# A change to a kernel

A Trainium2 kernel in raw Bass. Each change is traced through the code before it is run; then its result is given, and at the end why.

## The inputs

From the reference program:

~~~python
kernel_name = 'mk_perceiver_d1_seqx_r2_05b1f0'
~~~

The reference program's inputs, by name, type and shape:

~~~text
x: float32 [32, 32, 512]
ctx_1024: float32 [32, 257, 512]
mask_1x1xSxS2_ik0: int32 [1, 1, 32, 257]
L0_xattn_W_q: float32 [512, 512]
L0_xattn_b_q: float32 [512]
L0_xattn_W_k: float32 [512, 512]
L0_xattn_b_k: float32 [512]
L0_xattn_W_v: float32 [512, 512]
L0_xattn_b_v: float32 [512]
L0_xattn_W_o: float32 [512, 512]
L0_xattn_b_o: float32 [512]
L0_attn_Wq: float32 [512, 512]
L0_attn_Wk: float32 [512, 512]
L0_attn_Wv: float32 [512, 512]
L0_attn_Wg: float32 [512, 512]
L0_attn_bg: float32 [512]
L0_attn_Wo: float32 [512, 512]
L0_attn_bo: float32 [512]
L0_attn_ln_gamma: float32 [512]
L0_attn_ln_beta: float32 [512]
L0_ffn_W1: float32 [2048, 512]
L0_ffn_b1: float32 [2048]
L0_ffn_W2: float32 [512, 2048]
L0_ffn_b2: float32 [512]
~~~

## The kernel

This version passes the check below. Parts that the changes do not touch are left out, as marked.

~~~python
from contextlib import ExitStack
import numpy as np
import concourse.bass as bass
from concourse import mybir
ALU = mybir.AluOpType
ACT = mybir.ActivationFunctionType
AX_X = mybir.AxisListType.X
F32 = mybir.dt.float32
F32R = mybir.dt.float32r
BF16 = mybir.dt.bfloat16
I32 = mybir.dt.int32
RADD = bass.bass_isa.ReduceOp.add
P = 128
B, S, D = 32, 32, 512
KEYS = 257
KPAD = KEYS + 1
H, DH = 16, 32
C = D // P
HG = P // DH
T = B * S // P
SPT = P // S
FF = 2048
FC = FF // P
SCALE = float(DH) ** -0.5
MASKED = -(2.0 ** 100)
ROUND = 1.5 * 2.0 ** 23
QB = 127.0
ATT_EPS, RET_EPS, QUANT_EPS = 1e-5, 1e-3, 1e-5
BIG = 3.0e38
BASE = 16512
def build_block(nc, x, ctx_t, last_t, mask, ident, decay,
                w_xq, w_xk, w_xv, w_xo, w_q, w_k, w_v, w_g, w_o, w_1, w_2,
                b_xq, b_xk, b_xv, b_xo, b_g, b_o, gamma, beta, b_1, b_2, last_values, out):
    with ExitStack() as stack:
        def sb(name, shape, dt, offset):
            return nc.alloc_sbuf_tensor_at(name, [P] + shape, dt, offset=BASE + offset)
        def pair(name, shape, offset):
            size = 4 * int(np.prod(shape))
            return [sb(f"{name}_{p}", shape, F32R, offset + size * i) for i, p in enumerate(("high", "low"))]
        def sem(name):
            return stack.enter_context(nc.semaphore(name))
        K = 1024
        X = sb("X", [T, D], F32, 0)
# ... lines 44 to 48 left out
        def vec(name, shape):
            nonlocal small_at
            t = sb(name, shape, F32, small_at)
            small_at += -(-4 * int(np.prod(shape)) // 32) * 32
            return t
        def norm_vectors(name, n):
            return vec(name + "_stats", [n, 6]), vec(name + "_moments", [n, 2]), vec(name + "_veps", [n]), vec(name + "_rstd", [n])
# ... lines 56 to 69 left out
        U = 51 * K
        assert small_at <= U
        R = U + 80 * K
        END = 229344 - BASE
        wk, wv = pair("wk", [C, D], U), pair("wv", [C, D], U + 16 * K)
        qT = [sb(f"qT{half}", [C, 512], F32, U + (32 + 16 * half) * K) for half in range(2)]
        OT = sb("OT", [C, B * S], F32, U + 64 * K)
# ... lines 77 to 95 left out
        raw = sb("raw", [C, KPAD], F32, at + 6208)
        v_last = [sb(f"v_last{i}", [C, DH], F32, at + 4160 + 512 * i) for i in range(2)]
        assert at + 6208 + 4128 + 1056 + 4 * KEYS <= END
        wxo = pair("wxo", [C, D], U + 48 * K)
        oT = pair("oT", [C, B * S], U)
        wt = {"q": pair("wq", [C, D], R), "k": pair("wk_", [C, D], U + 64 * K), "o": pair("wo", [C, D], U + 48 * K),
              "v": [sb("wv_high", [C, D], F32R, R + 16 * K), sb("wv_low", [C, D], F32R, U + 40 * K)],
              "g": [sb("wg_high", [C, D], F32R, R + 24 * K), sb("wg_low", [C, D], F32R, U + 32 * K)]}
        placed = {"v": sb("wv_whole", [C, D], F32, U + 40 * K), "g": sb("wg_whole", [C, D], F32, U + 32 * K)}
        dec = sb("dec", [HG, C, P], F32, R + 32 * K)
        row_b1 = sb("row_b1", [FF], F32, U)
        row_gamma, row_beta, row_bg, row_bo, row_b2 = (
            sb(f"row_{n}", [D], F32, R + 64 * K + 2 * K * m) for m, n in enumerate(("gamma", "beta", "bg", "bo", "b2")))
        tn, rT_sb = sb("tn", [D], F32, R + 40 * K), sb("rT_sb", [C, P], F32, R + 40 * K)
        tT = pair("tT", [C, P], R + 42 * K)
        q_sb, k_sb = sb("q_sb", [D], F32, R + 46 * K), sb("k_sb", [D], F32, U + 8 * K)
        tqT, tkT = sb("tqT", [C, P], F32, U + 10 * K), sb("tkT", [C, P], F32, U + 12 * K)
        gT = pair("gT", [C, P], U + 10 * K)
        v_sb, z_sb, th_sb = (sb(n, [D], F32, U + (14 + 2 * m) * K) for m, n in enumerate(("v_sb", "z_sb", "th_sb")))
        s_sb = sb("s_sb", [HG, C, P], F32, U + 20 * K)
        r_sb, y_sb = sb("r_sb", [D], F32, U + 28 * K), sb("y_sb", [D], F32, U + 30 * K)
        h_sb, hq = sb("h_sb", [FF], F32, R + 48 * K), sb("hq", [FF], BF16, R + 56 * K)
        hqT = sb("hqT", [FC, P], BF16, R + 60 * K)
        yq, yqT = sb("yq", [D], BF16, R + 74 * K), sb("yqT", [C, P], BF16, R + 75 * K)
        assert R + 76 * K <= END
        bank = [stack.enter_context(nc.psum_tensor(f"bank{i}", [P, 512], F32)) for i in range(8)]
        bank_b = {i: bank[i][:, :].bitcast(BF16) for i in (0, 5, 6)}
        x_landed, ident_landed, small_landed = (
            [sem(f"x{k}_landed") for k in range(T // 2)], sem("ident_landed"), sem("small_landed"))
# ... lines 125 to 148 left out
        t_projected, qkv_kept = sem("t_projected"), sem("qkv_kept")
# ... lines 150 to 152 left out
        rT_kept, r_turned = sem("rT_kept"), sem("r_turned")
# ... lines 154 to 159 left out
        y_turned, yT_kept = sem("y_turned"), sem("yT_kept")
# ... lines 161 to 165 left out
            sem("ffn_projected"), sem("ffn_biased"), sem("out_ready"), sem("stored"))
        block = stack.enter_context(nc.Block())
        def later(n):
            return not isinstance(n, int) or n >= 1
        def hold(dve, place, signal, value):
            dve.wait_ge(signal, value)
            dve.memset(carrier[:, place:place + 1], 0.0)
        def chunked(w):
            return w.rearrange("(c p) n -> p c n", p=P)
        def product(pe, to, left, right):
            for c in range(C):
                for i, j in ((0, 0), (0, 1), (1, 0)):
                    last = pe.matmul(to, left(i, c), right(j, c), start=(c == 0 and i + j == 0),
                                     stop=(c == C - 1 and i == 1))
            return last
        staged_weights = [(w_xq, wxq), (w_xk, wk), (w_xv, wv), (w_xo, wxo)] + [
            (w, wt[n]) for w, n in ((w_q, "q"), (w_k, "k"), (w_o, "o"))]
        small = [(bxq[:, :], b_xq), (bxk[:, :], b_xk), (bxv[:, :], b_xv),
                 (lastT[:, :, :], last_t.rearrange("c p b -> p c b")),
                 (row_xo[:, :], b_xo.unsqueeze(0).broadcast_to([P, D]))]
        small += [(mask_i[S * j:S * (j + 1), :], mask) for j in range(HG)]
        tail_rows = [(dec[:, :, :, :], decay)]
        tail_rows += [(r[:, :], v.unsqueeze(0).broadcast_to([P, D])) for r, v in (
            (row_gamma, gamma), (row_beta, beta), (row_bg, b_g), (row_bo, b_o), (row_b2, b_2))]
        def staged_ready(eng, n):
            eng.wait_ge(stage_landed[n % 2], 16 * (n // 2 + 1))
        O_BANK = (0, 1, 7)
        QKVG_BANK = (0, 1, 3, 2)
        S_BANK = (5, 6, 3, 1)
        UP_BANK = (5, 6, 3, 4)
        @block.sync
        def _(sp):
            def load_weight(n):
                if n >= 2:
                    sp.wait_ge(weights_low, n - 1)
                    if n == 4:
                        sp.wait_ge(last_projected, 1)
                sp.dma_start(stage[n % 2][:, :, :], chunked(staged_weights[n][0])).then_inc(stage_landed[n % 2], 16)
            def load_tokens(k):
                part = slice(2 * k, 2 * k + 2)
                sp.dma_start(X[:, part, :], x.rearrange("(t p) d -> p t d", p=P)[:, part, :]).then_inc(x_landed[k], 16)
            load_tokens(0)
            load_tokens(1)
            load_weight(0)
            load_tokens(2)
            load_tokens(3)
            load_weight(1)
            load_weight(2)
            sp.wait_ge(inputs_set, 2)
            sp.dma_start(raw[:, :, 0:KEYS], ctx_t[:, :, 0, :].rearrange("c p k -> p c k")).then_inc(context_landed, 16)
            sp.wait_ge(last_kept, 2 * C - 1)
            sp.dma_start(last_values, vlast[0:B, :].rearrange("b (j w) -> b j w", j=HG)).then_inc(last_stored, 16)
            sp.wait_ge(last_stored, 16)
            def load_last(b, par):
                sp.dma_start(v_last[par][:, :, :],
                             last_values[bass.ds(b, 1), :, :].rearrange("b j w -> (b j) w").unsqueeze(1).broadcast_to(
                                 [HG, S, C * DH])).then_inc(last_landed[par], 16)
            load_last(0, 0)
            def load(b, par):
                sp.wait_ge(context_split, b)
                sp.dma_start(raw[:, :, 0:KEYS],
                             ctx_t[:, :, bass.ds(b, 1), :].rearrange("c p b k -> p c (b k)")).then_inc(context_landed, 16)
                if later(b - 1):
                    sp.wait_ge(last_weighed, b - 1)
                load_last(b, par)
            load(1, 1)
            with sp.Fori(1, B // 2) as i:
                load(2 * i, 0)
                load(2 * i + 1, 1)
            sp.wait_ge(ffn_step, 24)
            load_weight(3)
            load_weight(4)
            sp.wait_ge(queries_picked, B)
            for w, n in ((w_v, "v"), (w_g, "g")):
                sp.dma_start(placed[n][:, :, :], chunked(w)).then_inc(placed_landed[n], 16)
            load_weight(5)
            load_weight(6)
            sp.wait_ge(OT_kept, B)
            for dst, src in tail_rows:
                sp.dma_start(dst, src).then_inc(rows_landed, 16)
            sp.wait_ge(o_projected, T)
            sp.dma_start(row_b1[:, :], b_1.unsqueeze(0).broadcast_to([P, FF])).then_inc(b1_landed, 16)
            with sp.Fori(0, T) as t:
                sp.wait_ge(out_ready, t + 1)
                sp.dma_start(out[bass.ds(t * P, P), :], X[:, bass.ds(t, 1), :].rearrange("p t d -> p (t d)")).then_inc(stored, 16)
            sp.wait_ge(stored, 16 * T)
        @block.tensor
        def _(pe):
            def turn_x(t):
                pe.wait_ge(x_scaled, t + 1)
                if t >= 2:
                    pe.wait_ge(xT_low, t - 1)
                for c in range(C):
                    last = pe.transpose(bank[t % 2][:, c * P:(c + 1) * P], xn[:, t % 2, c * P:(c + 1) * P], idf[:, :])
                last.then_inc(x_turned, 1)
            def project_queries(n):
                half, g = n // C, n % C
                if g == 0:
                    pe.wait_ge(xT_low, (half + 1) * C)
                if n >= C:
                    pe.wait_ge(q_kept, n - C + 1)
                product(pe, bank[4 + n % 4][:, :], lambda i, c: wxq[i][:, c, g * P:(g + 1) * P],
                        lambda j, c: xT[half][j][:, c, :]).then_inc(q_projected, 1)
            pe.wait_ge(ident_landed, 16)
            for t in range(C):
# ... lines 271 to 288 left out
            def project_keys(b, par):
                pe.wait_ge(context_split, b + 1)
                for m in range(C):
# ... lines 292 to 297 left out
                    product(pe, bank[m % 3][:, 0:KPAD], lambda i, c: wk[i][:, c, m * P:(m + 1) * P],
                            lambda j, c: ctxs[par][j][:, c, :]).then_inc(keys_projected, 1)
            def project_values(b, par, half):
                pe.wait_ge(keys_kept, 4 * b + 2 + half)
                product(pe, bank[1 + half][:, :], lambda i, c: ctxs[par][i][:, c, half * P:(half + 1) * P],
                        lambda j, c: wv[j][:, c, :]).then_inc(values_projected, 1)
            def score_inputs(b):
                pe.wait_ge(queries_picked, b + 1)
                pe.wait_ge(keys_kept, 4 * b + 4)
            def score(b, par):
                for g in range(C):
                    for r in range(HG):
                        rows, place = slice(DH * r, DH * (r + 1)), (r + g) % HG
                        last = pe.matmul(bank[4 + g][S * place:S * (place + 1), 0:KEYS], qs[par][rows, g, :],
                                         kT[rows, g, :], start=True, stop=True)
                    last.then_inc(scores_ready, 1)
            def turn(b):
                pe.wait_ge(probs_ready, 4 * b + 4)
                for half in range(2):
                    for g in range(C):
                        last = pe.transpose(bank[4 + half][:, g * P:(g + 1) * P],
                                            probs[:, g, half * P:(half + 1) * P], idf[:, :])
                    last.then_inc(probs_turned, 1)
# ... lines 321 to 333 left out
            def turn_mixed(b):
                pe.wait_ge(mixed_kept, b + 1)
                pe.transpose(bank[3][:, P:2 * P], o_sb[:, :, :].rearrange("p g w -> p (g w)"), idf[:, :]).then_inc(mixed_turned, 1)
# ... lines 337 to 353 left out
            def project_output(t):
                pe.wait_ge(o_low, 1 + t // 2)
                if t >= 3:
                    pe.wait_ge(o_added, t - 2)
                product(pe, bank[O_BANK[t % 3]][:, :], lambda i, c: oT[i][:, c, t * P:(t + 1) * P],
                        lambda j, c: wxo[j][:, c, :]).then_inc(o_projected, 1)
            turn_mixed(B - 2)
            pe.wait_ge(weights_low, 4)
# ... lines 362 to 369 left out
            project_output(4)
            project_output(5)
            def turn_tokens(t):
                pe.wait_ge(t_scaled, t + 1)
                if later(t):
                    pe.wait_ge(gates_biased, t)
                for c in range(C):
                    last = pe.transpose(bank[2][:, c * P:(c + 1) * P], tn[:, c * P:(c + 1) * P], idf[:, :])
                last.then_inc(t_turned, 1)
            def project_tokens(t, n, ffn=True):
                if isinstance(t, int) and t == 0:
                    pe.wait_ge(*((weights_low, 5), (weights_low, 6), (placed_low, 1), (placed_low, 2))[n])
                    if n < 2:
                        pe.wait_ge(o_added, T - 1 + n)
                if n == 0:
                    pe.wait_ge(tT_low, t + 1)
                    if ffn:
                        pe.wait_ge(yT_kept, t - 1)
                if n == 1 and later(t):
                    pe.wait_ge(s_decayed, 4 * t)
                if n == 2 and ffn:
                    pe.wait_ge(h_biased, 4 * (t - 2) + 3)
                if n == 3 and later(t):
                    pe.wait_ge(gT_low, t)
                product(pe, bank[QKVG_BANK[n]][:, :], lambda i, c: tT[i][:, c, :],
                        lambda j, c: wt["qkvg"[n]][j][:, c, :]).then_inc(t_projected, 1)
            def turn_queries_keys(t):
                for n, source in enumerate((q_sb, k_sb)):
                    pe.wait_ge(qkv_kept, 3 * t + 1 + n)
                    for c in range(C):
                        last = pe.transpose(bank[n][:, c * P:(c + 1) * P], source[:, c * P:(c + 1) * P], idf[:, :])
                    last.then_inc(qk_turned, 1)
            def retention_scores(t, down, more):
                pe.wait_ge(tqT_kept, t + 1)
                pe.wait_ge(tkT_kept, t + 1)
                pe.wait_ge(qkv_kept, 3 * t + 3)
                if down and more:
                    pe.wait_ge(hT_kept, 2 * (t - 2) + 2)
                for g in range(C):
                    for j in range(HG):
                        rows = slice(DH * j, DH * (j + 1))
                        last = pe.matmul(bank[S_BANK[j]][:, g * P:(g + 1) * P], tkT[rows, g, :], tqT[rows, g, :],
                                         start=True, stop=True)
                        if g == C - 1:
                            last.then_inc(s_ready, 1)
            def retain(t):
                if later(t):
                    pe.wait_ge(r_added, t)
                pe.wait_ge(s_decayed, 4 * t + 4)
                for g in range(C):
                    for j in range(HG):
                        h = HG * g + j
                        last = pe.matmul(bank[4][DH * j:DH * (j + 1), g * P:(g + 1) * P],
                                         v_sb[:, h * DH:(h + 1) * DH], s_sb[:, j, g, :], start=True, stop=True)
                last.then_inc(retained, 1)
            def turn_retained(t, fed):
                if later(fed):
                    pe.wait_ge(ffn_biased, fed)
                pe.wait_ge(rT_kept, t + 1)
                for c in range(C):
                    last = pe.transpose(bank[7][:, c * P:(c + 1) * P], rT_sb[:, c, :], idf[:, :])
                last.then_inc(r_turned, 1)
            def turn_gated(t):
                pe.wait_ge(r_gated, t + 1)
                for c in range(C):
                    last = pe.transpose(bank[2][:, c * P:(c + 1) * P], r_sb[:, c * P:(c + 1) * P], idf[:, :])
                last.then_inc(g_turned, 1)
            def project_gated(t, to, ffn=True):
                pe.wait_ge(gT_low, t + 1)
                if isinstance(t, int) and t == 0:
                    pe.wait_ge(weights_low, 7)
                if ffn:
                    pe.wait_ge(h_biased, 4 * t)
                product(pe, bank[to][:, :], lambda i, c: gT[i][:, c, :],
                        lambda j, c: wt["o"][j][:, c, :]).then_inc(r_projected, 1)
            def turn_quantised(t):
                pe.wait_ge(y_ready, t + 1)
                for c in range(C):
                    last = pe.transpose(bank_b[0][:, c * P:(c + 1) * P], yq[:, c * P:(c + 1) * P], idb[:, :])
                last.then_inc(y_turned, 1)
            def feed_up(t, quarters):
                pe.wait_ge(yT_kept, t + 1)
                for n in quarters:
                    for c in range(C):
                        last = pe.matmul(bank[UP_BANK[n]][:, :], yqT[:, c, :], w1q[:, c, n * 512:(n + 1) * 512],
                                         start=(c == 0), stop=(c == C - 1))
                    last.then_inc(hidden, 1)
            def turn_hidden(t):
                for half in range(2):
                    pe.wait_ge(h_ready, 2 * t + 1 + half)
                    for c in range(FC // 2):
                        f = half * FC // 2 + c
                        last = pe.transpose(bank_b[5 + half][:, c * P:(c + 1) * P], hq[:, f * P:(f + 1) * P], idb[:, :])
                    last.then_inc(h_turned, 1)
            def feed_down(t, chunks=range(FC), to=7):
                for f in chunks:
                    if f % (FC // 2) == 0:
                        pe.wait_ge(hT_kept, 2 * t + 1 + f // (FC // 2))
                    last = pe.matmul(bank[to][:, :], hqT[:, f, :], w2q[:, f, :], start=(f == 0), stop=(f == FC - 1))
                if chunks[-1] == FC - 1:
                    last.then_inc(ffn_projected, 1)
            def tail(t, back=True, down=True, more=True):
                project_tokens(t, 0, down)
                project_tokens(t, 1, down)
                if back:
                    turn_gated(t - 1)
                project_tokens(t, 2, down)
                if back:
                    project_gated(t - 1, 4, down)
                turn_queries_keys(t)
                if down and more:
                    turn_hidden(t - 2)
                project_tokens(t, 3, down)
                retention_scores(t, down, more)
                if down and more:
                    feed_down(t - 2)
                if more:
                    turn_tokens(t + 1)
                if back:
                    turn_quantised(t - 1)
                retain(t)
                if back:
                    feed_up(t - 1, (0, 1))
                turn_retained(t, 0 if not down else t - 1 if more else t - 2)
                if back:
                    feed_up(t - 1, (2, 3))
            turn_tokens(0)
            project_output(T - 2)
            pe.wait_ge(OT_kept, B)
            project_output(T - 1)
            tail(0, back=False, down=False)
            tail(1, down=False)
            with pe.Fori(2, T - 1) as t:
                tail(t)
            tail(T - 1, more=False)
            pe.wait_ge(h_biased, 4 * (T - 2) + 2)
            turn_hidden(T - 3)
# ... lines 507 to 522 left out
        def _(act):
# ... lines 524 to 526 left out
            def split_weight(n):
                staged_ready(act, n)
                act.activation(staged_weights[n][1][0][:, :, :], stage[n % 2][:, :, :], ACT.Copy).then_inc(weights_high, 1)
            def x_high(t):
                act.wait_ge(x_turned, t + 1)
                act.activation(xT[t // C][0][:, :, t % C * P:(t % C + 1) * P], bank[t % 2][:, :].rearrange("p (c n) -> p c n", c=C),
                               ACT.Copy).then_inc(xT_high, 1)
            def keep_queries(n):
                half, g = n // C, n % C
                act.wait_ge(q_projected, n + 1)
                act.activation(qT[half][:, g, :], bank[4 + n % 4][:, :], ACT.Identity,
                               bias=bxq[:, g:g + 1]).then_inc(q_kept, 1)
# ... lines 539 to 554 left out
            for g in range(C):
                to = vlast[0:B, :].rearrange("b (j g w) -> b g j w", j=HG, g=C)[:, g, :, :]
                of = bank[3][0:B, :].rearrange("b (g j w) -> b g j w", g=C, j=HG)[:, g, :, :]
                act.activation(to[:, g:HG, :], of[:, 0:HG - g, :], ACT.Copy).then_inc(last_kept, 1)
                if g:
                    act.activation(to[:, 0:g, :], of[:, HG - g:HG, :], ACT.Copy).then_inc(last_kept, 1)
            keep_queries(6)
            keep_queries(7)
            def keep_keys(b, m):
                act.wait_ge(keys_projected, 4 * b + m + 1)
                act.activation(kT[:, m, :], bank[m % 3][:, 0:KEYS], ACT.Identity,
                               bias=bxk[:, m:m + 1]).then_inc(keys_kept, 1)
            def exponentiate(b, g):
                act.wait_ge(scores_masked, 4 * b + g + 1)
                act.activation(probs[:, g, :], probs[:, g, :], ACT.Exp, bias=nmax[:, g:g + 1], scale=-1.0,
                               accum_out=rowsum[:, g:g + 1]).then_inc(exps_ready, 1)
            def keep_values(b, par, half):
                act.wait_ge(values_projected, 2 * b + half + 1)
                act.activation(vals[:, par, half, :], bank[1 + half][:, :], ACT.Copy).then_inc(values_kept, 1)
            def keep_turned(b):
                for half in range(2):
                    act.wait_ge(probs_turned, 2 * b + half + 1)
                    act.activation(pT[:, half, :, :], bank[4 + half][:, :].rearrange("p (g n) -> p g n", g=C), ACT.Copy).then_inc(probs_kept, 1)
            def sequence(b, par):
                if later(b):
# ... lines 580 to 591 left out
            def sum_magnitudes(n, k):
                act.wait_ge(ffn_landed[k], 8 * (n - k) + 16)
                flat = stage[k][:, :, :].rearrange("p c n -> p (c n)")
                act.activation(flat, flat, ACT.Abs,
                               accum_out=w_sums[:, :, :].rearrange("p m c -> p (m c)")[:, bass.ds(n, 1)]).then_inc(ffn_summed, 1)
# ... lines 597 to 610 left out
            def tokens_high(t):
                act.wait_ge(t_turned, t + 1)
                act.activation(tT[0][:, :, :], bank[2][:, :].rearrange("p (c n) -> p c n", c=C), ACT.Copy).then_inc(tT_high, 1)
            def output_high(k):
                part = slice(256 * k, 256 * k + 256)
                if k == T // 2 - 1:
                    act.wait_ge(OT_kept, B)
                act.activation(oT[0][:, :, part], OT[:, :, part], ACT.Copy).then_inc(o_high, 1)
            def split_placed(n):
                act.wait_ge(placed_landed[n], 16)
                act.activation(wt[n][0][:, :, :], placed[n][:, :, :], ACT.Copy).then_inc(placed_high, 1)
            act.wait_ge(keys_projected, C * B)
            act.wait_ge(OT_kept, B - 4)
# ... lines 624 to 638 left out
            def keep_projected(t, n):
                act.wait_ge(t_projected, 4 * t + n + 1)
                act.activation((q_sb, k_sb, v_sb)[n][:, :], bank[QKVG_BANK[n]][:, :], ACT.Copy).then_inc(qkv_kept, 1)
            def keep_queries_keys(t):
                for n, (to, kept) in enumerate(((tqT, tqT_kept), (tkT, tkT_kept))):
                    act.wait_ge(qk_turned, 2 * t + n + 1)
                    act.activation(to[:, :, :], bank[n][:, :].rearrange("p (c n) -> p c n", c=C), ACT.Copy).then_inc(kept, 1)
            def activate_hidden(t, n):
                act.wait_ge(h_biased, 4 * t + n + 1)
                part = h_sb[:, n * 512:(n + 1) * 512]
                act.activation(part, part, ACT.Gelu).then_inc(h_active, 1)
            def gated_high(t):
                act.wait_ge(g_turned, t + 1)
                act.activation(gT[0][:, :, :], bank[2][:, :].rearrange("p (c n) -> p c n", c=C), ACT.Copy,
                               scale=0.5).then_inc(gT_high, 1)
            def keep_hidden(t, half):
                act.wait_ge(h_turned, 2 * t + half + 1)
                act.activation(hqT[:, half * FC // 2:(half + 1) * FC // 2, :],
                               bank_b[5 + half][:, :].rearrange("p (c n) -> p c n", n=P), ACT.Copy).then_inc(hT_kept, 1)
            def keep_quantised(t):
                act.wait_ge(y_turned, t + 1)
                act.activation(yqT[:, :, :], bank_b[0][:, 0:D].rearrange("p (c n) -> p c n", c=C), ACT.Copy).then_inc(yT_kept, 1)
            def tail(t, back=True, down=True, more=True):
                if down:
                    for n in range(4):
                        activate_hidden(t - 2, n)
                keep_projected(t, 0)
                keep_projected(t, 1)
                if back:
                    gated_high(t - 1)
                keep_projected(t, 2)
                keep_queries_keys(t)
                if down and more:
                    keep_hidden(t - 2, 0)
                    keep_hidden(t - 2, 1)
                act.wait_ge(gates_biased, t + 1)
                act.activation(th_sb[:, :], z_sb[:, :], ACT.Tanh, scale=0.5).then_inc(tanh_ready, 1)
                if more:
                    tokens_high(t + 1)
                if back:
                    keep_quantised(t - 1)
                act.wait_ge(retained, t + 1)
                act.activation(rT_sb[:, :, :], bank[4][:, :].rearrange("p (g n) -> p g n", g=C), ACT.Copy).then_inc(rT_kept, 1)
            act.wait_ge(o_projected, T)
            split_weight(6)
            tail(0, back=False, down=False)
            tail(1, down=False)
            with act.Fori(2, T - 1) as t:
                tail(t)
            tail(T - 1, more=False)
            activate_hidden(T - 2, 0)
            activate_hidden(T - 2, 1)
# ... lines 691 to 703 left out
        def _(pool):
# ... lines 705 to 709 left out
            def invert_deviation(norm, eps, n, n_moments, moments, veps, rstd, t):
                _, mom, ve, rs = norm
                pool.wait_ge(moments, n_moments)
                pool.tensor_tensor(ve[:, 0:n], mom[:, 0:n, 1], eps[:, 0:n], ALU.add).then_inc(veps, 1)
                pool.wait_ge(veps, t + 1)
                pool.tensor_tensor(rs[:, 0:n], ve[:, 0:n], minus_half[:, 0:n], ALU.pow).then_inc(rstd, 1)
# ... lines 716 to 723 left out
            def pick_queries(b, par, half):
                if later(b - 1):
                    pool.wait_ge(scores_ready, 4 * (b - 1))
                pool.tensor_copy(qs[par][:, :, :],
                                 qT[half][:, :, bass.ds(b * S - 512 * half, S)]).then_inc(queries_picked, 1)
# ... lines 729 to 732 left out
            def load_chunk(n):
                to = stage[n % 2][:, :, :] if chunks[n].ndim == 3 else flat[n % 2]
                pool.dma_start(to, chunks[n]).then_inc(ffn_landed[n % 2], 16)
            def chunk_ready(n):
                pool.wait_ge(ffn_landed[n % 2], 16 * (n // 2 + 1))
            def pass_chunk(n):
                pool.wait_ge(ffn_summed, n + 1)
                load_chunk(n + 2)
# ... lines 741 to 750 left out
            def quantise_chunk(n, between):
# ... lines 752 to 759 left out
                between()
                pool.tensor_scalar(to, at, -1.0, None, ALU.max).then_inc(ffn_step, 1)
                pool.wait_ge(ffn_step, 3 * m + 3)
                if n + 2 < 16:
# ... lines 764 to 781 left out
            def add_bias(t):
                pool.wait_ge(t_scaled, t + 1)
                at = X[:, bass.ds(t, 1), :].rearrange("p t d -> p (t d)")
                pool.tensor_tensor(at, at, row_bo[:, :], ALU.add).then_inc(t_rebiased, 1)
            def deviations(t):
                invert_deviation(t_norm, eps_ln, 1, t + 2, t_moments, t_veps, t_rstd, t + 1)
                invert_deviation(y_norm, eps_ln, 1, t, y_moments, y_veps, y_rstd, t - 1)
                add_bias(t + 1)
                invert_deviation(r_norm, eps_retention, 1, t + 1, r_moments, r_veps, r_rstd, t)
# ... lines 791 to 802 left out
        def _(dve):
            def split_weight(n):
                dve.wait_ge(weights_high, n + 1)
                high, low = staged_weights[n][1]
                dve.tensor_tensor(low[:, :, :], stage[n % 2][:, :, :], high[:, :, :].bitcast(F32),
                                  ALU.subtract).then_inc(weights_low, 1)
            def measure_x(k):
                dve.wait_ge(x_landed[k], 16)
                for t in (2 * k, 2 * k + 1):
                    dve.bn_stats(x_norm[0][:, t, :], X[:, t, :]).then_inc(x_stats, 1)
                for t in (2 * k, 2 * k + 1):
                    dve.wait_ge(x_stats, t + 1)
                    dve.bn_aggr(x_norm[1][:, t, :], x_norm[0][:, t, :]).then_inc(x_moments, 1)
            def scale_x(t):
                dve.wait_ge(x_rstd, t // 2 + 1)
                dve.wait_ge(x_moments, t + 1)
                if t >= 2:
                    dve.wait_ge(x_turned, t - 1)
                dve.tensor_scalar(xn[:, t % 2, :], X[:, t, :], x_norm[1][:, t, 0:1], x_norm[3][:, t:t + 1],
                                  ALU.subtract, ALU.mult).then_inc(x_scaled, 1)
            def x_low(t):
                dve.wait_ge(xT_high, t + 1)
                high, low = [part[:, :, t % C * P:(t % C + 1) * P] for part in xT[t // C]]
                dve.tensor_tensor(low, bank[t % 2][:, :].rearrange("p (c n) -> p c n", c=C),
                                  high.bitcast(F32), ALU.subtract).then_inc(xT_low, 1)
# ... lines 828 to 870 left out
            def mask_scores(b, g):
                if g == 0 and later(b):
                    hold(dve, 5, last_weighed, b)
                hold(dve, g, scores_ready, 4 * b + g + 1)
                dve.tensor_tensor_reduce(out=probs[:, g, :], in0=bank[4 + g][:, 0:KEYS], in1=mbias[:, :], scale=-SCALE,
                                         scalar=BIG, op0=ALU.add, op1=ALU.min,
                                         accum_out=nmax[:, g:g + 1]).then_inc(scores_masked, 1)
            def invert_sums(b, pair_):
                dve.wait_ge(exps_ready, 4 * b + 2 * pair_ + 2)
                part = slice(2 * pair_, 2 * pair_ + 2)
                dve.reciprocal(rrow[:, part], rowsum[:, part]).then_inc(sums_inverted, 1)
            def normalise(b, g):
                dve.wait_ge(sums_inverted, 2 * b + g // 2 + 1)
                dve.tensor_scalar(probs[:, g, :], probs[:, g, :], rrow[:, g:g + 1], None, ALU.mult).then_inc(probs_ready, 1)
            def weigh_last(b, par, nth):
                dve.wait_ge(last_landed[par], 16 * nth + 16)
                if later(b):
                    dve.wait_ge(mixed_kept, b)
                hold(dve, 6, probs_ready, 4 * b + 4)
                dve.tensor_tensor(last_part[:, :, :], v_last[par][:, :, :],
                                  probs[:, :, KEYS - 1:KEYS].broadcast_to([P, C, DH]), ALU.mult).then_inc(last_weighed, 1)
            def keep_mixed(b):
                dve.wait_ge(last_weighed, b + 1)
                dve.wait_ge(mixed, b + 1)
                dve.tensor_tensor(o_sb[:, :, :], last_part[:, :, :], bank[3][:, 0:P].rearrange("p (g w) -> p g w", g=C),
                                  ALU.add).then_inc(mixed_kept, 1)
            def keep_output(b):
                dve.wait_ge(mixed_turned, b + 1)
                dve.tensor_tensor(OT[:, :, bass.ds(b * S, S)], bank[3][:, P:2 * P].rearrange("p (j q) -> p j q", j=HG),
                                  bxv[:, :].unsqueeze(2).broadcast_to([P, HG, S]), ALU.add).then_inc(OT_kept, 1)
            def softmax(b):
                invert_sums(b, 0)
                normalise(b, 0)
                normalise(b, 1)
                invert_sums(b, 1)
                normalise(b, 2)
                normalise(b, 3)
            def sequence(b, par, nth, more=True):
                if later(b):
                    for g in range(C):
# ... lines 911 to 934 left out
            sequence(B - 1, 1, B // 2 - 1, more=False)
            def tile(t):
                return X[:, bass.ds(t, 1), :].rearrange("p t d -> p (t d)")
            def moments_of(source, norm, stats, moments, n, place):
                dve.bn_stats(norm[0][:, 0, :], source).then_inc(stats, 1)
                hold(dve, place, stats, n)
                dve.bn_aggr(norm[1][:, 0, :], norm[0][:, 0, :]).then_inc(moments, 1)
            def measure_tokens(t):
                moments_of(tile(t), t_norm, t_stats, t_moments, t + 1, 4)
            def scale_tokens(t):
                dve.wait_ge(t_rstd, t + 1)
                dve.tensor_scalar(tn[:, :], tile(t), t_norm[1][:, 0, 0:1], t_norm[3][:, 0:1],
                                  ALU.subtract, ALU.mult).then_inc(t_scaled, 1)
            def tokens_low(t):
                dve.wait_ge(tT_high, t + 1)
                dve.tensor_tensor(tT[1][:, :, :], bank[2][:, :].rearrange("p (c n) -> p c n", c=C),
                                  tT[0][:, :, :].bitcast(F32), ALU.subtract).then_inc(tT_low, 1)
            def output_low(k):
                dve.wait_ge(o_high, k + 1)
                part = slice(256 * k, 256 * k + 256)
                dve.tensor_tensor(oT[1][:, :, part], OT[:, :, part], oT[0][:, :, part].bitcast(F32),
                                  ALU.subtract).then_inc(o_low, 1)
            def split_placed(n, count):
                dve.wait_ge(placed_high, count)
                high, low = wt[n]
                dve.tensor_tensor(low[:, :, :], placed[n][:, :, :], high[:, :, :].bitcast(F32),
                                  ALU.subtract).then_inc(placed_low, 1)
            def add_output(t):
                dve.wait_ge(o_projected, t + 1)
                dve.tensor_tensor(X[:, t, :], X[:, t, :], bank[O_BANK[t % 3]][:, :], ALU.add).then_inc(o_added, 1)
# ... lines 965 to 994 left out
            def quantiser(scales, step, n, weight):
                dve.wait_ge(step, 4 * n + 1)
                dve.tensor_scalar(scales[:, 1:2], scales[:, 0:1], QUANT_EPS, 1.0 / QB, ALU.max, ALU.mult).then_inc(step, 1)
                dve.wait_ge(step, 4 * n + 2)
                dve.reciprocal(scales[:, 2:3], scales[:, 1:2]).then_inc(step, 1)
                dve.tensor_scalar(scales[:, 3:4], scales[:, 1:2], w_scale[:, weight:weight + 1], None, ALU.mult).then_inc(step, 1)
                dve.wait_ge(step, 4 * n + 4)
            def measure_normed(t):
                moments_of(tile(t), y_norm, y_stats, y_moments, t + 1, 5)
            def quantise_tokens(t):
# ... lines 1005 to 1007 left out
                dve.wait_ge(y_scaled, t + 1)
                dve.tensor_reduce(y_quant[:, 0:1], y_sb[:, :], AX_X, ALU.max, apply_absolute_value=True).then_inc(y_step, 1)
                quantiser(y_quant, y_step, t, 0)
                dve.tensor_scalar(y_sb[:, :], y_sb[:, :], y_quant[:, 2:3], ROUND, ALU.mult, ALU.add).then_inc(y_rounded, 1)
                dve.wait_ge(y_rounded, t + 1)
                dve.tensor_scalar(yq[:, :], y_sb[:, :], ROUND, QB, ALU.subtract, ALU.min).then_inc(y_ready, 1)
            def bias_hidden(t, n):
                part = slice(n * 512, (n + 1) * 512)
                dve.wait_ge(hidden, 4 * t + n + 1)
                dve.scalar_tensor_tensor(out=h_sb[:, part], in0=bank[UP_BANK[n]][:, :], scalar=y_quant[:, 3:4],
                                         in1=row_b1[:, part], op0=ALU.mult, op1=ALU.add).then_inc(h_biased, 1)
            def gate(t):
                dve.wait_ge(t_projected, 4 * t + 4)
                dve.tensor_tensor(z_sb[:, :], bank[QKVG_BANK[3]][:, :], row_bg[:, :], ALU.add).then_inc(gates_biased, 1)
            def finish_gate(t):
                dve.wait_ge(tanh_ready, t + 1)
                dve.scalar_tensor_tensor(out=z_sb[:, :], in0=th_sb[:, :], scalar=1.0, in1=z_sb[:, :],
                                         op0=ALU.add, op1=ALU.mult).then_inc(gates_ready, 1)
            def decay_scores(t):
                for j in range(HG):
                    dve.wait_ge(s_ready, 4 * t + j + 1)
                    dve.tensor_tensor(s_sb[:, j, :, :], bank[S_BANK[j]][:, :].rearrange("p (c n) -> p c n", c=C),
                                      dec[:, j, :, :], ALU.mult).then_inc(s_decayed, 1)
            def measure_part(t, n, parts):
                size = FF // parts
                dve.wait_ge(h_active, 4 * t + (n + 1) * 4 // parts)
                dve.tensor_reduce(h_max[:, n:n + 1], h_sb[:, n * size:(n + 1) * size], AX_X, ALU.max,
                                  apply_absolute_value=True).then_inc(h_measured, 1)
            def scale_hidden(t, parts, measured, scales):
                dve.wait_ge(h_measured, measured)
                dve.tensor_reduce(scales[:, 0:1], h_max[:, 0:parts], AX_X, ALU.max).then_inc(h_step, 1)
                quantiser(scales, h_step, t, 1)
            def quantise_hidden(t, half, scales=h_quant):
                part = slice(half * FF // 2, (half + 1) * FF // 2)
                dve.tensor_scalar(h_sb[:, part], h_sb[:, part], scales[:, 2:3], ROUND, ALU.mult, ALU.add).then_inc(h_rounded, 1)
                dve.wait_ge(h_rounded, 2 * t + half + 1)
                dve.tensor_scalar(hq[:, part], h_sb[:, part], ROUND, QB, ALU.subtract, ALU.min).then_inc(h_ready, 1)
            def scale_retained(t):
                dve.wait_ge(r_turned, t + 1)
                moments_of(bank[7][:, :], r_norm, r_stats, r_moments, t + 1, 6)
                dve.wait_ge(r_moments, t + 1)
                dve.scalar_tensor_tensor(out=r_sb[:, :], in0=bank[7][:, :], scalar=r_norm[1][:, 0, 0:1],
                                         in1=row_gamma[:, :], op0=ALU.subtract, op1=ALU.mult).then_inc(r_scaled, 1)
            def gate_retained(t):
                dve.wait_ge(r_rstd, t + 1)
                dve.wait_ge(r_scaled, t + 1)
                dve.scalar_tensor_tensor(out=r_sb[:, :], in0=r_sb[:, :], scalar=r_norm[3][:, 0:1],
                                         in1=row_beta[:, :], op0=ALU.mult, op1=ALU.add).then_inc(r_shifted, 1)
                dve.wait_ge(r_shifted, t + 1)
                dve.wait_ge(gates_ready, t + 1)
                dve.tensor_tensor(r_sb[:, :], r_sb[:, :], z_sb[:, :], ALU.mult).then_inc(r_gated, 1)
            def add_forward(t, part=h_sb[:, 0:D], scales=h_quant, place=7):
                dve.wait_ge(ffn_projected, t + 1)
                dve.scalar_tensor_tensor(out=part, in0=bank[place][:, :], scalar=scales[:, 3:4],
                                         in1=row_b2[:, :], op0=ALU.mult, op1=ALU.add).then_inc(ffn_biased, 1)
                dve.wait_ge(ffn_biased, t + 1)
                dve.tensor_tensor(tile(t), tile(t), part, ALU.add).then_inc(out_ready, 1)
                dve.wait_ge(out_ready, t + 1)
            def gated_low(t):
                dve.wait_ge(gT_high, t + 1)
                dve.scalar_tensor_tensor(out=gT[1][:, :, :], in0=bank[2][:, :].rearrange("p (c n) -> p c n", c=C),
                                         scalar=0.5, in1=gT[0][:, :, :].bitcast(F32), op0=ALU.mult,
                                         op1=ALU.subtract).then_inc(gT_low, 1)
            def add_retained(t, place):
                dve.wait_ge(r_projected, t + 1)
                dve.wait_ge(t_rebiased, t + 1)
                dve.tensor_tensor(tile(t), tile(t), bank[place][:, :], ALU.add).then_inc(r_added, 1)
                hold(dve, 7, r_added, t + 1)
            def tail(t, back=True, down=True, more=True):
                if back:
                    scale_retained(t - 1)
                if down:
                    bias_hidden(t - 2, 0)
                if back:
                    gate_retained(t - 1)
                if down:
                    for n in range(1, 4):
                        bias_hidden(t - 2, n)
                if down:
                    measure_part(t - 2, 0, 2)
                    measure_part(t - 2, 1, 2)
                    scale_hidden(t - 2, 2, 2 * (t - 2) + 2, h_quant)
                if back:
                    gated_low(t - 1)
                if down:
                    quantise_hidden(t - 2, 0)
                    quantise_hidden(t - 2, 1)
                if more:
                    measure_tokens(t + 1)
                if back:
                    add_retained(t - 1, 4)
                    measure_normed(t - 1)
                if more:
                    scale_tokens(t + 1)
                if back:
                    quantise_tokens(t - 1)
                gate(t)
                decay_scores(t)
                if down and more:
                    add_forward(t - 2)
                finish_gate(t)
                if more:
                    tokens_low(t + 1)
# ... lines 1111 to 1142 left out
                measure_part(T - 1, n, 4)
            scale_hidden(T - 1, 4, 2 * (T - 2) + 8, h_quant)
            quantise_hidden(T - 1, 0)
            quantise_hidden(T - 1, 1)
            add_forward(T - 2, part=r_sb[:, :], scales=last_quant, place=2)
            add_forward(T - 1, part=r_sb[:, :])
def shape_constants():
    ident = np.eye(P, dtype=np.float32)
    gammas = 1.0 - 2.0 ** (-5.0 - np.arange(H, dtype=np.float64))
    s, t = np.meshgrid(np.arange(P), np.arange(P), indexing="ij")
    seen = (s // S == t // S) & (t >= s)
    decay = np.where(seen[None], gammas[:, None, None] ** np.maximum(t - s, 0)[None], 0.0) / np.sqrt(float(DH))
    decay = decay.reshape(C, HG, P, P).transpose(2, 1, 0, 3)
    return ident, np.ascontiguousarray(decay.astype(np.float32))
def layout(inputs):
    f = {n: np.asarray(a) for n, a in inputs.items()}
    ident, decay = shape_constants()
    ctx = f["ctx_1024"]
    def by_place(a):
        heads = a.reshape(C, HG, DH, -1)
        return np.stack([np.stack([heads[g, (p - g) % HG] for g in range(C)]) for p in range(HG)]).reshape(D, -1)
    turned = ctx.transpose(2, 0, 1).reshape(C, P, B, KEYS)
    arrays = {
        "x": f["x"].reshape(B * S, D), "ctx_t": turned, "last_t": turned[:, :, :, KEYS - 1],
        "mask": f["mask_1x1xSxS2_ik0"].reshape(S, KEYS), "ident": ident, "decay": decay,
        "w_xq": f["L0_xattn_W_q"], "w_xk": f["L0_xattn_W_k"], "w_xv": f["L0_xattn_W_v"], "w_xo": by_place(f["L0_xattn_W_o"]),
        "w_q": f["L0_attn_Wq"], "w_k": f["L0_attn_Wk"], "w_v": f["L0_attn_Wv"], "w_g": f["L0_attn_Wg"],
        "w_o": f["L0_attn_Wo"], "w_1": f["L0_ffn_W1"].T, "w_2": f["L0_ffn_W2"].T,
        "b_xq": f["L0_xattn_b_q"].reshape(C, P).T, "b_xk": f["L0_xattn_b_k"].reshape(C, P).T,
        "b_xv": by_place(f["L0_xattn_b_v"]).reshape(C, P).T, "b_xo": f["L0_xattn_b_o"], "b_g": f["L0_attn_bg"],
        "b_o": f["L0_attn_bo"], "gamma": f["L0_attn_ln_gamma"], "beta": f["L0_attn_ln_beta"],
        "b_1": f["L0_ffn_b1"], "b_2": f["L0_ffn_b2"],
    }
    return {n: np.ascontiguousarray(a) for n, a in arrays.items()}
def kernel(**inputs):
# ... lines 1178 to 1181 left out
    args = {n: nc.dram_tensor(f"in_{n}", a.shape, mybir.dt.from_np(a.dtype), kind="ExternalInput").ap()
            for n, a in arrays.items()}
    last_values = nc.dram_tensor("last_values", (B, HG, C * DH), F32, kind="Internal").ap()
    out = nc.dram_tensor("out", (B * S, D), F32, kind="ExternalOutput").ap()
# ... lines 1186 to 1189 left out
~~~

## The check

Each version is built for the chip and then run in the instruction-level simulator with its race detector on. The run must end, and the outputs must be finite and agree with the reference within bounds. A version can fail by a data race, a semaphore race, a deadlock, NaN or inf, wrong values, a read of memory that it has not written, or a refusal by the build. The simulator fills memory that was never written with NaN and refuses most reads of bytes that still belong to an earlier tile.

## Change 1, to the kernel above

~~~diff
--- before.py
+++ after.py
@@ -102,7 +102,7 @@
               "v": [sb("wv_high", [C, D], F32R, R + 16 * K), sb("wv_low", [C, D], F32R, U + 40 * K)],
               "g": [sb("wg_high", [C, D], F32R, R + 24 * K), sb("wg_low", [C, D], F32R, U + 32 * K)]}
         placed = {"v": sb("wv_whole", [C, D], F32, U + 40 * K), "g": sb("wg_whole", [C, D], F32, U + 32 * K)}
-        dec = sb("dec", [HG, C, P], F32, R + 32 * K)
+        dec = sb("dec", [HG, C, S], F32, R + 32 * K)
         row_b1 = sb("row_b1", [FF], F32, U)
         row_gamma, row_beta, row_bg, row_bo, row_b2 = (
             sb(f"row_{n}", [D], F32, R + 64 * K + 2 * K * m) for m, n in enumerate(("gamma", "beta", "bg", "bo", "b2")))
@@ -112,7 +112,7 @@
         tqT, tkT = sb("tqT", [C, P], F32, U + 10 * K), sb("tkT", [C, P], F32, U + 12 * K)
         gT = pair("gT", [C, P], U + 10 * K)
         v_sb, z_sb, th_sb = (sb(n, [D], F32, U + (14 + 2 * m) * K) for m, n in enumerate(("v_sb", "z_sb", "th_sb")))
-        s_sb = sb("s_sb", [HG, C, P], F32, U + 20 * K)
+        s_sb = sb("s_sb", [HG, C, S], F32, U + 20 * K)
         r_sb, y_sb = sb("r_sb", [D], F32, U + 28 * K), sb("y_sb", [D], F32, U + 30 * K)
         h_sb, hq = sb("h_sb", [FF], F32, R + 48 * K), sb("hq", [FF], BF16, R + 56 * K)
         hqT = sb("hqT", [FC, P], BF16, R + 60 * K)
@@ -172,8 +172,10 @@
             dve.memset(carrier[:, place:place + 1], 0.0)
         def chunked(w):
             return w.rearrange("(c p) n -> p c n", p=P)
-        def product(pe, to, left, right):
+        def product(pe, to, left, right, before_last=None):
             for c in range(C):
+                if before_last and c == C - 1:
+                    before_last()
                 for i, j in ((0, 0), (0, 1), (1, 0)):
                     last = pe.matmul(to, left(i, c), right(j, c), start=(c == 0 and i + j == 0),
                                      stop=(c == C - 1 and i == 1))
@@ -192,6 +194,7 @@
         O_BANK = (0, 1, 7)
         QKVG_BANK = (0, 1, 3, 2)
         S_BANK = (5, 6, 3, 1)
+        R_BANK = (1, 3, 4, 0)
         UP_BANK = (5, 6, 3, 4)
         @block.sync
         def _(sp):
@@ -376,7 +379,7 @@
                 for c in range(C):
                     last = pe.transpose(bank[2][:, c * P:(c + 1) * P], tn[:, c * P:(c + 1) * P], idf[:, :])
                 last.then_inc(t_turned, 1)
-            def project_tokens(t, n, ffn=True):
+            def project_tokens(t, n, ffn=True, before_last=None):
                 if isinstance(t, int) and t == 0:
                     pe.wait_ge(*((weights_low, 5), (weights_low, 6), (placed_low, 1), (placed_low, 2))[n])
                     if n < 2:
@@ -392,40 +395,46 @@
                 if n == 3 and later(t):
                     pe.wait_ge(gT_low, t)
                 product(pe, bank[QKVG_BANK[n]][:, :], lambda i, c: tT[i][:, c, :],
-                        lambda j, c: wt["qkvg"[n]][j][:, c, :]).then_inc(t_projected, 1)
+                        lambda j, c: wt["qkvg"[n]][j][:, c, :], before_last).then_inc(t_projected, 1)
             def turn_queries_keys(t):
                 for n, source in enumerate((q_sb, k_sb)):
                     pe.wait_ge(qkv_kept, 3 * t + 1 + n)
                     for c in range(C):
                         last = pe.transpose(bank[n][:, c * P:(c + 1) * P], source[:, c * P:(c + 1) * P], idf[:, :])
                     last.then_inc(qk_turned, 1)
-            def retention_scores(t, down, more):
+            def scores_inputs(t, down, more):
                 pe.wait_ge(tqT_kept, t + 1)
                 pe.wait_ge(tkT_kept, t + 1)
                 pe.wait_ge(qkv_kept, 3 * t + 3)
                 if down and more:
                     pe.wait_ge(hT_kept, 2 * (t - 2) + 2)
+            def retention_scores(t):
                 for g in range(C):
                     for j in range(HG):
                         rows = slice(DH * j, DH * (j + 1))
-                        last = pe.matmul(bank[S_BANK[j]][:, g * P:(g + 1) * P], tkT[rows, g, :], tqT[rows, g, :],
-                                         start=True, stop=True)
+                        for i in range(SPT):
+                            seq = slice(S * i, S * (i + 1))
+                            last = pe.matmul(bank[S_BANK[j]][seq, g * S:(g + 1) * S], tkT[rows, g, seq], tqT[rows, g, seq],
+                                             start=True, stop=True)
                         if g == C - 1:
                             last.then_inc(s_ready, 1)
-            def retain(t):
+            def retain_inputs(t):
                 if later(t):
                     pe.wait_ge(r_added, t)
                 pe.wait_ge(s_decayed, 4 * t + 4)
+            def retain(t):
                 for g in range(C):
-                    for j in range(HG):
-                        h = HG * g + j
-                        last = pe.matmul(bank[4][DH * j:DH * (j + 1), g * P:(g + 1) * P],
-                                         v_sb[:, h * DH:(h + 1) * DH], s_sb[:, j, g, :], start=True, stop=True)
+                    for i in range(SPT):
+                        seq = slice(S * i, S * (i + 1))
+                        for j in range(HG):
+                            h = HG * g + j
+                            last = pe.matmul(bank[R_BANK[i]][DH * j:DH * (j + 1), 256 + g * S:256 + (g + 1) * S],
+                                             v_sb[seq, h * DH:(h + 1) * DH], s_sb[seq, j, g, :], start=True, stop=True)
                 last.then_inc(retained, 1)
             def turn_retained(t, fed):
                 if later(fed):
                     pe.wait_ge(ffn_biased, fed)
-                pe.wait_ge(rT_kept, t + 1)
+                pe.wait_ge(rT_kept, SPT * (t + 1))
                 for c in range(C):
                     last = pe.transpose(bank[7][:, c * P:(c + 1) * P], rT_sb[:, c, :], idf[:, :])
                 last.then_inc(r_turned, 1)
@@ -479,12 +488,13 @@
                 turn_queries_keys(t)
                 if down and more:
                     turn_hidden(t - 2)
-                project_tokens(t, 3, down)
-                retention_scores(t, down, more)
+                project_tokens(t, 3, down, lambda: scores_inputs(t, down, more))
+                retention_scores(t)
                 if down and more:
                     feed_down(t - 2)
                 if more:
                     turn_tokens(t + 1)
+                retain_inputs(t)
                 if back:
                     turn_quantised(t - 1)
                 retain(t)
@@ -678,7 +688,9 @@
                 if back:
                     keep_quantised(t - 1)
                 act.wait_ge(retained, t + 1)
-                act.activation(rT_sb[:, :, :], bank[4][:, :].rearrange("p (g n) -> p g n", g=C), ACT.Copy).then_inc(rT_kept, 1)
+                for i in range(SPT):
+                    act.activation(rT_sb[:, :, S * i:S * (i + 1)],
+                                   bank[R_BANK[i]][:, 256:256 + P].rearrange("p (g n) -> p g n", g=C), ACT.Copy).then_inc(rT_kept, 1)
             act.wait_ge(o_projected, T)
             split_weight(6)
             tail(0, back=False, down=False)
@@ -1026,7 +1038,7 @@
             def decay_scores(t):
                 for j in range(HG):
                     dve.wait_ge(s_ready, 4 * t + j + 1)
-                    dve.tensor_tensor(s_sb[:, j, :, :], bank[S_BANK[j]][:, :].rearrange("p (c n) -> p c n", c=C),
+                    dve.tensor_tensor(s_sb[:, j, :, :], bank[S_BANK[j]][:, 0:P].rearrange("p (c n) -> p c n", c=C),
                                       dec[:, j, :, :], ALU.mult).then_inc(s_decayed, 1)
             def measure_part(t, n, parts):
                 size = FF // parts
@@ -1149,10 +1161,9 @@
 def shape_constants():
     ident = np.eye(P, dtype=np.float32)
     gammas = 1.0 - 2.0 ** (-5.0 - np.arange(H, dtype=np.float64))
-    s, t = np.meshgrid(np.arange(P), np.arange(P), indexing="ij")
-    seen = (s // S == t // S) & (t >= s)
-    decay = np.where(seen[None], gammas[:, None, None] ** np.maximum(t - s, 0)[None], 0.0) / np.sqrt(float(DH))
-    decay = decay.reshape(C, HG, P, P).transpose(2, 1, 0, 3)
+    s, t = np.meshgrid(np.arange(S), np.arange(S), indexing="ij")
+    decay = np.where((t >= s)[None], gammas[:, None, None] ** np.maximum(t - s, 0)[None], 0.0) / np.sqrt(float(DH))
+    decay = np.tile(decay.reshape(C, HG, S, S).transpose(2, 1, 0, 3), (SPT, 1, 1, 1))
     return ident, np.ascontiguousarray(decay.astype(np.float32))
 def layout(inputs):
     f = {n: np.asarray(a) for n, a in inputs.items()}
~~~

### Trace

1. The diff, hunk by hunk.
- `dec` and `s_sb` become [4, 4, 32] fp32, 2 KiB instead of 8 KiB, at the same offsets.
- `product` and `project_tokens` gain `before_last`.
- `R_BANK = (1, 3, 4, 0)` is new.
- The waits of `retention_scores` move into `scores_inputs`, called inside the g-projection. The score matmuls become 32x32x32, four per (g, j), into banks 5, 6, 3, 1.
- The waits of `retain` move into `retain_inputs`, called before `turn_quantised`. `retain` writes columns 256..383 of banks 1, 3, 4, 0.
- `turn_retained` waits for `SPT * (t + 1)` of `rT_kept`. ACT evacuates in four activations, each with one increment.
- `decay_scores` reads `[:, 0:P]` of each score bank.
- `shape_constants` builds a [128, 4, 4, 32] table.

2. Shapes of the scores. SPT = 128 // 32 = 4. For j=2, i=1, g=3, lhsT is `tkT[64:96, 3, 32:64]`, rhs is the same slice of tqT, and the output is bank 3, partitions 32..63, columns 96..127. K, M and N are 32, so row tile 2, column tile 1. The partition starts 0/32/64/96 match what `score` already uses. Over g and i, all 128 partitions and columns 0..127 of each bank are written before DVE reads `0:P`. Row tile j always goes to its own bank S_BANK[j], so the rule in the Trainium skill's PSUM page against two row tiles in one bank holds here.

3. Is the decay table still right? `reshape(C, HG, S, S).transpose(2, 1, 0, 3)` gives [s, j, g, t] with head 4g+j. Tiling by 4 on axis 0 gives [128, 4, 4, 32]. Partition 32i+s holds decay for s, for every sequence. The old table held exactly that block, with zeros off the diagonal blocks. The DRAM shape comes from the array, and `dec[:, :, :, :]` matches it.

4. Values of `retain`. For g, i, j: lhsT `v_sb[32i:32i+32, h*32:...]`, rhs `s_sb[seq, j, g, :]`, output partitions 32j.., columns 256+32g.. of R_BANK[i]. ACT views 256..383 as (g n), n=32, and writes `rT_sb[:, :, 32i:32i+32]`. That restores rT_sb[dim, g, token] as before. Row tile i has its own bank, so no two row tiles of this group share one. Every matmul has start=True and stop=True and accumulates nothing, so clearing has_written bits loses no sum.

5. Counts. `rT_kept` rises by 4 per tile: t=0 waits 4, t=3 waits 16, t=7 waits 32. `s_ready` still rises once per j at g=3, after the fourth sequence: 4 per tile. `s_decayed` remains 4 per tile; `retained` remains 1. The printed waiter of rT_kept is the one in `turn_retained`, which was updated.

6. Can the wait inside the g-projection deadlock? `scores_inputs` needs tqT_kept, tkT_kept, qkv_kept 3t+3 and hT_kept 2(t-2)+2. Their sources on PE, `turn_queries_keys(t)`, projection 2 and `turn_hidden(t-2)`, are issued before projection 3. ACT reaches `keep_queries_keys` and `keep_hidden` before `act.wait_ge(gates_biased, t + 1)`, its first step needing projection 3. At t=0 and 1 down is False and the hT wait is absent; at T-1 more is False. No cycle arises.

7. Can the earlier `retain_inputs` deadlock? It needs r_added t and s_decayed 4t+4. DVE gets to `decay_scores(t)` after `quantise_tokens(t-1)`, `gate(t)` and the four s_ready. The printed parts of those need PE's `project_gated`, projection 3 and scores, all earlier on PE, and nothing from `turn_quantised(t-1)`. ACT needs y_turned only in `keep_quantised`, after `tokens_high`, whose transpose precedes `retain_inputs`. Some lines of `quantise_tokens` are left out; its printed tail depends on no later PE work.

8. Are banks 1, 3 and 4 free at `retain`? Bank 1 was last read by DVE as score j=3 and bank 3 as score j=2; `s_decayed >= 4t+4` closes both. Bank 4 was read by `add_retained(t - 1, 4)`, closed by `r_added >= t`. After `retained`, PE goes to banks 5 and 6 for feed_up quarters 0 and 1, then bank 7; `turn_retained` waits for all four rT_kept before quarters 2 and 3 overwrite banks 3 and 4. The next projection into bank 0 follows that wait too.

9. Bank 0 as written by `retain`. At t=1 back is True and PE issues:
`turn_quantised(0)`: transposes into `bank_b[0][:, 0:512]` bf16, bytes 0..1023, fp32 columns 0..255, last one incrementing y_turned to 1.
`retain(1)`: i=3 writes bank 0, columns 256+32g.., partitions 32j...
ACT meanwhile does `act.wait_ge(y_turned, t + 1)` and then copies `bank_b[0][:, 0:D]`, all 128 partitions. Which line keeps the i=3 writes away from that copy? The inputs of `retain` were waited for before `turn_quantised`, and `retain` itself now holds no wait. The yT_kept wait is in `feed_up`, after `retain`. Nothing orders the copy against the writes.

10. Do the bytes overlap? Columns 0..255 against 256..383: bytes 1024..1535, disjoint. The copied values are therefore not overwritten in a byte model. But the Trainium skill's PSUM page states that a TensorE write and a ScalarE read on the same bank and 32-partition quadrant at once collide, disjoint columns included, and that the rule is to guard by bank x quadrant. Both accesses cover quadrants 0..3 of bank 0.

11. Do they meet in time? `retain` is 64 small matmuls, with i=3 among them in every g. At an issue floor near 25 ns that is about 1.6 us. The ACT copy of 512 elements takes some 0.6 us and may begin once the last transpose completes. Their spans overlap at t=1, at the middle trips 2..6 and at t=7. At t=0 back is False, so no reader exists. The old `retain` wrote bank 4 alone and never met this copy.

12. Remaining places. The smaller s_sb and dec stay inside their old ranges. rT_sb shares R+40K with tn; turn_tokens(t+1) has read tn before `retained`, and the next tn write follows `r_turned`. s_sb is rewritten only after `scale_retained(t-1)` waited for r_turned, hence after the previous `retain`.

13. Weighing. Values, counts and waits hold together. The unclosed access is PE's bank 0 write in `retain(t)` against ACT's `keep_quantised(t - 1)` read, first met at t=1. The bytes are disjoint, so a detector that compares only bytes would let it through; one that treats a bank as the unit would stop there. The forecast is a PSUM bank conflict, with real doubt on that granularity.

Verdict before the run: it fails with a data race (chance of passing: 45 in 100).

### Result

The version failed with a data race.

~~~text
PsumBankConflict: PSUM bank conflict (core 0): Activation READ(bank0) and the earlier PE WRITE(bank0) both use PSUM bank 0, partitions 0-31, and nothing orders them: the earlier instruction is PE instruction #4709 and engine Activation is only synchronized with PE instructions through #4696.
Prior Instruction I-1552 :  PE Matmult out=[dt.float32@bank0_set+256:[[512, 32], [1, 32]]] in=[dt.float32@s_sb_164_set+49152:[[512, 32], [1, 32]], dt.float32@v_sb_161_set+49152:[[512, 32], [1, 32]]] start_tensor_calc=True stop_tensor_calc=True tile_size=(32, 32) tile_position=(96, 0) 
Current Instruction I-2802 : ACT Activation wait:S[y_turned]>=1 out=[dt.bfloat16@yqT_171_set:[[512, 128], [1, 512]]] in=[dt.bfloat16@bank0_set:[[1024, 128], [1, 512]], 0, 1, 0] func=ActivationFunctionType.Copy  update:S[yT_kept]++1
~~~

## Trying a fix

Step 9 found it: Activation's `y_turned` >= 1 read of bank 0 is ordered only through PE #4696, while #4709, 13 later, writes bank0+256 at tile (96, 0), so i=3, g=0, j=0. `yT_kept` can be waited for before `retain`; banks 5 and 6 would meet `feed_up` in its present order.

~~~diff
--- before.py
+++ after.py
@@ -498,4 +498,5 @@
                 if back:
                     turn_quantised(t - 1)
+                    pe.wait_ge(yT_kept, t)
                 retain(t)
                 if back:
~~~

`keep_quantised(t - 1)` raises `yT_kept` to t, so the wait puts every bank 0 write of `retain(t)` after the copy, from t=1 to 7. ACT reaches that copy needing only earlier PE work, `h_biased` of tile t - 2, `gates_biased` and the transposes of `turn_tokens` and `turn_quantised`, so no cycle forms. No count changes. The remaining risk is a second bank conflict or an unseen reader in the left-out epilogue; a pass is the likelier outcome. Chance of passing: 85 in 100.

The patched version passed the check.

The pass confirms that PE's wait for `yT_kept` >= t closes the bank 0 conflict and that the added wait does not deadlock in the simulator; the patched version was not run on a chip. The patch cures the fault. It also holds the 12 matmuls on banks 1, 3 and 4 before the first i=3 one, giving up their overlap with the copy, and puts a wait back directly before `retain`, partly against the hoisting.

## Why change 1 failed

The deciding rule is bank and partitions rather than bytes: the Trainium skill's PSUM page asks for a guard by bank x 32-partition quadrant, and the checker applies the same unit. In the kernel before change 1 `retain` wrote only bank 4, so the copy out of `bank_b[0]` needed no guard against it. A chip would be harmed if the two overlap: that page reports a collision error and mostly wrong read data, even at disjoint columns.

The trace in hindsight. Step 9 decided it, by finding `yT_kept` waited for only after `retain`; step 10 gave the bank x quadrant rule. The recount holds: 64 matmuls at 25 ns give 1.6 us, and 186 + 0.833 x 512 ns is about 0.6 us for the ACT copy. Step 11's "Their spans overlap" rests on those estimates and no run on a chip. Step 7 touched left-out lines of `quantise_tokens`; neither the failure nor its cure turned on them. The failure settles step 13's open doubt about granularity: the checker objected although the columns are disjoint, and it did so at t=1, as step 13 placed the first meeting.

To carry over. When a change sends matmul output to an additional PSUM bank, list the other engines' reads and writes of that bank in the 32-partition quadrants that the output covers, and show by waits that each one has finished before the new write or starts after it. Disjoint columns do not replace that order.
